# Splitting each key/value head's preparation: tiles 0–7 ahead of the group, tiles 8–15 beside its first query tiles, with new row buffers and semaphore counts

A Trainium2 kernel in raw Bass, reviewed for correctness before it was run.

## The reference

~~~python
import numpy as np
import jax
import jax.numpy as jnp
def _softmax(x, axis=-1):
    return jax.nn.softmax(x, axis=axis)
def _gelu(x):
    return jax.nn.gelu(x, approximate=True)
def _silu(x):
    return jax.nn.silu(x)
def _sigmoid(x):
    return jax.nn.sigmoid(x)
def _layernorm(x, axis=-1, eps=1e-05):
    m = jnp.mean(x, axis=axis, keepdims=True)
    v = jnp.var(x, axis=axis, keepdims=True)
    return (x - m) / jnp.sqrt(v + eps)
def _scatter_add(tgt, idx, src, axis=0):
    return tgt.at[idx].add(src)
def _segment_sum(src, seg, n):
    return jax.ops.segment_sum(src, seg, n)
kernel_name = 'mk_seq_preln_d1_jaxref_r8_d4477a'
def setup_inputs(seed: int=0):
    np.random.seed(seed)
    _w = jnp.asarray
    def _L0_attn_setup():
        import jax, jax.numpy as jnp
        import numpy as np
        HIDDEN = 256
        NUM_HEADS = 16
        NUM_KV_HEADS = 4
        HEAD_DIM = 128
        EPS = 1e-06
        B, S = (2, 256)
        def rms_norm(x, weight, eps=EPS):
            var = jnp.mean(jnp.square(x.astype(jnp.float32)), axis=-1, keepdims=True)
            xn = x.astype(jnp.float32) * jax.lax.rsqrt(var + eps)
            return weight * xn
        key = jax.random.key(seed)
        ks = jax.random.split(key, 5)
        sc_in = 1.0 / np.sqrt(HIDDEN)
        sc_o = 1.0 / np.sqrt(NUM_HEADS * HEAD_DIM)
        x = jax.random.normal(ks[0], (B, S, HIDDEN), dtype=jnp.float32)
        Wq = jax.random.normal(ks[1], (HIDDEN, NUM_HEADS * HEAD_DIM), dtype=jnp.float32) * sc_in
        Wk = jax.random.normal(ks[2], (HIDDEN, NUM_KV_HEADS * HEAD_DIM), dtype=jnp.float32) * sc_in
        Wv = jax.random.normal(ks[3], (HIDDEN, NUM_KV_HEADS * HEAD_DIM), dtype=jnp.float32) * sc_in
        Wo = jax.random.normal(ks[4], (NUM_HEADS * HEAD_DIM, HIDDEN), dtype=jnp.float32) * sc_o
        gq = jnp.ones((HEAD_DIM,), dtype=jnp.float32)
        gk = jnp.ones((HEAD_DIM,), dtype=jnp.float32)
        return {'x': x, 'Wq': Wq, 'Wk': Wk, 'Wv': Wv, 'Wo': Wo, 'gq': gq, 'gk': gk}
    _L0_attn_in = _L0_attn_setup()
    def _L0_ffn_setup():
        import jax, jax.numpy as jnp
        import numpy as np
        HIDDEN = 256
        INTER = 704
        B, S = (2, 256)
        def _ternary(key, shape):
            return jax.random.randint(key, shape, -1, 2).astype(jnp.float32)
        key = jax.random.key(seed)
        ks = jax.random.split(key, 7)
        x = jax.random.normal(ks[0], (B, S, HIDDEN), dtype=jnp.float32)
        gate_w = _ternary(ks[1], (INTER, HIDDEN))
        up_w = _ternary(ks[2], (INTER, HIDDEN))
        down_w = _ternary(ks[3], (HIDDEN, INTER))
        gate_s = jax.random.uniform(ks[4], (INTER,), minval=0.01, maxval=0.1, dtype=jnp.float32)
        up_s = jax.random.uniform(ks[5], (INTER,), minval=0.01, maxval=0.1, dtype=jnp.float32)
        down_s = jax.random.uniform(ks[6], (HIDDEN,), minval=0.01, maxval=0.1, dtype=jnp.float32)
        return {'x': x, 'gate_w': gate_w, 'up_w': up_w, 'down_w': down_w, 'gate_s': gate_s, 'up_s': up_s, 'down_s': down_s}
    _L0_ffn_in = _L0_ffn_setup()
    _d = {'L0_attn_x': _L0_attn_in['x'], 'L0_attn_Wq': _L0_attn_in['Wq'], 'L0_attn_Wk': _L0_attn_in['Wk'], 'L0_attn_Wv': _L0_attn_in['Wv'], 'L0_attn_Wo': _L0_attn_in['Wo'], 'L0_attn_gq': _L0_attn_in['gq'], 'L0_attn_gk': _L0_attn_in['gk'], 'L0_ffn_gate_w': _L0_ffn_in['gate_w'], 'L0_ffn_up_w': _L0_ffn_in['up_w'], 'L0_ffn_down_w': _L0_ffn_in['down_w'], 'L0_ffn_gate_s': _L0_ffn_in['gate_s'], 'L0_ffn_up_s': _L0_ffn_in['up_s'], 'L0_ffn_down_s': _L0_ffn_in['down_s']}
    _x0 = _d['L0_attn_x']
    _d['L0_attn_x'] = jax.random.normal(jax.random.fold_in(jax.random.key(seed), 1), (1, 2048, 256), dtype=_x0.dtype)
    del _x0
    return _d
def reference(L0_attn_x, L0_attn_Wq, L0_attn_Wk, L0_attn_Wv, L0_attn_Wo, L0_attn_gq, L0_attn_gk, L0_ffn_gate_w, L0_ffn_up_w, L0_ffn_down_w, L0_ffn_gate_s, L0_ffn_up_s, L0_ffn_down_s):
    def _L0_attn_ref(x, Wq, Wk, Wv, Wo, gq, gk):
        import jax, jax.numpy as jnp
        import numpy as np
        HIDDEN = 256
        NUM_HEADS = 16
        NUM_KV_HEADS = 4
        HEAD_DIM = 128
        EPS = 1e-06
        B, S = (2, 256)
        def rms_norm(x, weight, eps=EPS):
            var = jnp.mean(jnp.square(x.astype(jnp.float32)), axis=-1, keepdims=True)
            xn = x.astype(jnp.float32) * jax.lax.rsqrt(var + eps)
            return weight * xn
        Bx, Sx, _ = x.shape
        H, KV, D = (NUM_HEADS, NUM_KV_HEADS, HEAD_DIM)
        q = rms_norm((x @ Wq).reshape(Bx, Sx, H, D), gq)
        k = rms_norm((x @ Wk).reshape(Bx, Sx, KV, D), gk)
        v = (x @ Wv).reshape(Bx, Sx, KV, D)
        n_rep = H // KV
        k = jnp.repeat(k, n_rep, axis=2)
        v = jnp.repeat(v, n_rep, axis=2)
        scale = D ** (-0.5)
        attn = jnp.einsum('bqhd,bkhd->bhqk', q, k) * scale
        causal = jnp.tril(jnp.ones((Sx, Sx), dtype=bool))
        attn = jnp.where(causal, attn, -jnp.inf)
        attn = jax.nn.softmax(attn, axis=-1)
        out = jnp.einsum('bhqk,bkhd->bqhd', attn, v).reshape(Bx, Sx, H * D)
        return out @ Wo
    def _L0_ffn_ref(x, gate_w, up_w, down_w, gate_s, up_s, down_s):
        import jax, jax.numpy as jnp
        import numpy as np
        HIDDEN = 256
        INTER = 704
        B, S = (2, 256)
        def _ternary(key, shape):
            return jax.random.randint(key, shape, -1, 2).astype(jnp.float32)
        b, s, h = x.shape
        xf = x.reshape(b * s, h)
        g = jnp.einsum('th,ih->ti', xf, gate_w) * gate_s
        u = jnp.einsum('th,ih->ti', xf, up_w) * up_s
        hdn = jax.nn.silu(g) * u
        out = jnp.einsum('ti,hi->th', hdn, down_w) * down_s
        return out.reshape(b, s, -1)
    x = L0_attn_x
    x = x + _L0_attn_ref(_layernorm(x, axis=-1), L0_attn_Wq, L0_attn_Wk, L0_attn_Wv, L0_attn_Wo, L0_attn_gq, L0_attn_gk)
    x = x + _L0_ffn_ref(_layernorm(x, axis=-1), L0_ffn_gate_w, L0_ffn_up_w, L0_ffn_down_w, L0_ffn_gate_s, L0_ffn_up_s, L0_ffn_down_s)
    return x
_drawn_inputs = setup_inputs
def setup_inputs(seed=0):
    import zlib
    import numpy as np
    out = dict(_drawn_inputs(seed))
    spreads = {'L0_attn_gq': (1.0, 0.6), 'L0_attn_gk': (1.0, 0.6)}
    factors = {}
    for name, (base, spread) in spreads.items():
        noise = np.random.default_rng([zlib.crc32(name.encode()), seed]).standard_normal(out[name].shape)
        drawn = base * np.exp(spread * noise) if base else spread * noise
        out[name] = jnp.asarray(drawn.astype(out[name].dtype))
    for name, factor in factors.items():
        out[name] = (out[name] * factor).astype(out[name].dtype)
    return out
~~~

## The kernel before

This version passed the check below.

Parts that the change does not touch are left out, as marked.

~~~python
from contextlib import ExitStack
import concourse.bass as bass
from concourse import mybir
fp32 = mybir.dt.float32
fp32r = mybir.dt.float32r
bf16 = mybir.dt.bfloat16
ALU = mybir.AluOpType
ACT = mybir.ActivationFunctionType
AX = mybir.AxisListType
P = 128
ROWS = 2048
HID = 256
HEADS = 16
GROUPS = 4
GH = HEADS // GROUPS
D = 128
INTER = 704
BANK = 512
RMS_EPS = 1e-6
LN_EPS = 1e-5
MASKED = -1e30
NT = ROWS // P
CT = HID // P
QW = GH * D
MT = -(-INTER // P)
IPAD = MT * P
CHUNK = BANK
NCH = ROWS // CHUNK
TPC = CHUNK // P
PAIRS = NT // 2
LAG = 2
TBANKS = 3
PBUFS = 4
MINI = 3
TWO = [0 if i < MINI else (i + 1) // 4 + 1 for i in range(NT)]
WQ0, WKV0, WO0 = 0, CT * QW, CT * QW + CT * 2 * D
WCOLS = WO0 + GH * HID
W_PARTS = ((WKV0, WO0), (WQ0, WKV0), (WO0, WCOLS))
def score_blocks(i):
    n = (i + 1) * P
    return [(b, min(BANK, n - b)) for b in range(0, n, BANK)]
def normalised(i, h):
    n = i + 1
    if h < GH - 1 or i < MINI:
        return [(0, n)]
    return [(0, TWO[i]), (TWO[i], n)]
def quarter(n, h):
    return range(n * h // GH, n * (h + 1) // GH)
def first_steps():
    def stats(c):
        return [("stats", 4 * c, 4 * c + 4), ("root", 4 * c, 4 * c + 4)]
    def chunk(kind, c, size=4):
        return [(kind, t) for t in range(size * c, size * (c + 1))]
    steps = stats(0) + stats(1) + chunk("norm", 0) + stats(2) + chunk("norm", 1) + chunk("nT", 0, 2)
    steps += [("split", 0), ("split", 1)] + stats(3) + chunk("norm", 2) + chunk("nT", 1, 2) + chunk("kv", 0)
    steps += chunk("norm", 3) + chunk("nT", 2, 2) + [("kn", 0)] + chunk("kv", 1) + [("kT", 0), ("v", 0)]
    steps += chunk("nT", 3, 2) + [("kn", 1)] + chunk("kv", 2) + [("kT", 1), ("v", 1)]
    steps += [("kn", 2), ("q", 0), ("q_square", 0)] + chunk("kv", 3) + [("kT", 2), ("kn", 3), ("v", 2), ("qT", 0), ("q_sums", 0)]
    return steps + [("q_scale", 0), ("kT", 3), ("v", 3)]
def next_head(j):
    if j < 0:
        return [("kv", t) for t in range(6)]
    steps = {0: [("kv", 6), ("kn", 0)], 1: [("kv", 7), ("split", 1)], 2: [("kv", 8), ("kT", 0)], 3: [("kv", 9), ("kn", 1)],
             4: [("kv", 10)], 5: [("kv", 11), ("kT", 1)], 6: [("q", 0), ("kn", 2), ("q_square", 0), ("v", 0)],
             7: [("kv", 12)], 8: [("kv", 13), ("kT", 2)], 9: [("kv", 14), ("q_sums", 0), ("q_scale", 0)],
             10: [("kv", 15), ("v", 1)], 12: [("kn", 3)], 14: [("v", 2)]}
    return steps.get(j, [])
def second_layernorm(j):
    if j < 0:
        return [("norm", t) for t in range(4, 8)] + [("nT", r) for r in range(4)] + [("pads",)]
    steps = []
    if j in (1, 2, 3, 4):
        steps.append(("norm", 7 + j))
    if j in (9, 11, 13):
        steps.append(("norm", NT - 4 + (j - 9) // 2))
    if j == 3:
        steps += [("stats", NT - 4, NT - 1), ("root", NT - 4, NT - 1)]
    due = {0: ("ffw", 6), 2: ("ffw", 7), 3: ("ffw", 8), 5: ("nT", 4), 6: ("nT", 5), 8: ("ffw", 0), 10: ("ffw", 1), 12: ("ffw", 2), 14: ("nT", 6)}
    return steps + ([due[j]] if j in due else [])
def group_steps(last):
    steps = [("q", 1), ("q_square", 1)]
    beside = second_layernorm if last else next_head
    products, projections = [], []
    def finish(unit):
        steps.extend(("wo", u) for u in projections)
        steps.extend(("pv",) + p for p in products)
        products.clear()
        steps.append(("outT", unit))
        projections[:] = [unit]
    for i in range(NT + 1):
        sums_head = 1 if i == 0 else 0
        for h in range(GH):
            scores = [("score", i, h, b) for b in range(len(score_blocks(i)))] if i < NT else []
            tiles = quarter(i, h)
            steps += scores
            if i == NT and h == 0:
                steps.append(("inv",))
                if last:
                    steps += [("norm", t) for t in range(4)]
            if i >= 2 and 0 in tiles:
                finish(i - 2)
            if i == NT and h == 0:
                steps += beside(-1)
            for j in tiles:
                steps.append(("pT", i - 1, j))
                if j >= 1 and projections:
                    steps.append(("wo", projections.pop()))
                products.append((i - 1, j))
                if len(products) > LAG:
                    steps.append(("pv",) + products.pop(0))
                if i == NT:
                    steps += beside(j)
            if h == 1 and i < NT - 2:
                steps.append(("q", i + 2))
            if h == sums_head and i < NT - 1:
                steps.append(("q_sums", i + 1))
            if h == 0 and i < NT - 1:
                steps.append(("qT", i + 1))
            if i < NT:
                steps.append(("end", i, h))
            if h == sums_head and i < NT - 1:
                steps.append(("q_scale", i + 1))
            if h == 1 and i < NT - 2:
                steps.append(("q_square", i + 2))
            if (i, h) == (NT - 1, 3) and not last:
                steps.append(("split", 0))
            if (i, h) == (0, 2):
                steps.append(("split", 2))
            if last and h == 3 and i < NT and i % 4 == 1 and i > 4:
                steps += [("stats", i - 5, i - 1), ("root", i - 5, i - 1)]
    finish(NT - 1)
    if last:
        steps += [("ffw", n) for n in (3, 4, 5)]
        steps += [("wo", NT - 1), ("stats", NT - 1, NT), ("root", NT - 1, NT), ("norm", NT - 1)]
        return steps + [("gate_up", 0, 0), ("nT", 7)]
    return steps + [("kT", 3), ("qT", 0), ("v", 3), ("wo", NT - 1)]
def scalar_steps(steps):
    out, exps = [], []
    for step in steps:
        if step[0] == "score":
            exps.append(step)
        elif step[0] in ("q", "end"):
            out += exps + [step]
            exps = []
        else:
            out.append(step)
            if step[0] in ("pT", "qT") and exps:
                out.append(exps.pop(0))
    return out
def numbered(steps, kinds):
    found = [s for s in steps if s[0] in kinds]
    return {s: n for n, s in enumerate(found)}, len(found)
class Part:
    def __init__(self, steps, before, looped=False):
        self.steps = steps
        self.before = before
        self.slot, slots = numbered(steps, ("kv", "q", "score"))
        self.tslot, tslots = numbered(steps, ("nT", "kT", "qT", "pT", "wo", "ffw"))
        self.hslot, hslots = numbered(steps, ("nT", "kT", "qT", "pT", "ffw"))
        self.last_counts = 1 + -tslots % TBANKS if looped else 1
        self.sizes = (slots, tslots + self.last_counts - 1, hslots)
        self.looped = looped
        self.layernorm = 0 if before[0] == 0 else 1
        self.roots = [s for s in steps if s[0] == "root"]
        self.roots_before = 4 * self.layernorm
    def root_number(self, t):
        return self.roots_before + 1 + [a <= t < b for _, a, b in self.roots].index(True)
    def number(self, which, found, step, g):
        at = self.before[which] + found[step]
        return g * self.sizes[which] + at if self.looped else at
    def slot_number(self, step, g):
        return self.number(0, self.slot, step, g)
    def t_number(self, step, g):
        return self.number(1, self.tslot, step, g)
    def h_number(self, step, g):
        return self.number(2, self.hslot, step, g)
    def after(self, times=1):
        return tuple(b + times * n for b, n in zip(self.before, self.sizes))
def block_kernel(nc, x, Wq, Wk, Wv, Wo, gq, gk, gate_w, up_w, down_w, gate_s, up_s, down_s, out):
# ... lines 180 to 182 left out
    T_END = final.after()[1]
# ... lines 184 to 189 left out
    with ctx:
        def sb(name, shape, dt):
            return ctx.enter_context(nc.sbuf_tensor(name, shape, dt))
        def sem(name):
            return ctx.enter_context(nc.semaphore(name))
# ... lines 195 to 222 left out
        gain = sb("gain", [P, 1], fp32)
        k_ssq = sb("k_ssq", [P, NT], fp32)
        k_var = sb("k_var", [P, NT], fp32)
        k_rstd = sb("k_rstd", [P, NT], fp32)
        q_ssq = sb("q_ssq", [P, 2, GH], fp32)
        q_var = sb("q_var", [P, 2, GH], fp32)
        q_scale = sb("q_scale", [P, 2, GH], fp32)
        q_scale_neg = sb("q_scale_neg", [P, 2, GH], fp32)
        block_max = sb("block_max", [P, 2, GH, 4], fp32)
# ... lines 232 to 234 left out
        row_sum = sb("row_sum", [P, 2, GH], fp32)
        row_inv = sb("row_inv", [P, 2, GH], fp32)
        gate_half = sb("gate_half", [P, MT], fp32)
        gate_col = sb("gate_col", [P, MT], fp32)
        up_col = sb("up_col", [P, MT], fp32)
        down_row = sb("down_row", [P, HID], fp32)
        odd = probs[1][:, :, :].rearrange("p h n -> p (h n)")
        ff = odd[:, 0:8 * CHUNK].rearrange("p (k a n) -> p k a n", k=4, a=2)
        ff_tanh, ff_gate, ff_part, ff_hidden = (ff[:, k, :, :] for k in range(4))
        y_part = odd[:, 8 * CHUNK:8 * CHUNK + TPC * HID].rearrange("p (t n) -> p t n", n=HID)
        even = probs[0][:, :, :].rearrange("p h n -> p (h n)")
        rows = even[:, 0:NT * HID].rearrange("p (t c) -> p t c", c=HID)
        kv_rows = rows
        rest = even[:, NT * HID:]
        squares = rest[:, 0:NT * D].rearrange("p (t d) -> p t d", d=D)
        gate_raw = rest[:, 0:MT * HID].rearrange("p (m c) -> p m c", c=HID)
        up_raw = rest[:, MT * HID:2 * MT * HID].rearrange("p (m c) -> p m c", c=HID)
        down_raw = w_raw[:, 0:CT * IPAD].rearrange("p (r i) -> p r i", i=IPAD)
        ffw = [(kT_hi, kT_lo), (v_hi, v_lo), (w_hi, w_lo)]
        slot_bank = [ctx.enter_context(nc.psum_tensor(f"slot{n}", [P, BANK], fp32)) for n in range(4)]
        tslot_bank = [ctx.enter_context(nc.psum_tensor(f"tslot{n}", [P, BANK], fp32)) for n in range(TBANKS)]
        outT_bank = ctx.enter_context(nc.psum_tensor("outT", [P, BANK], fp32))
        down_bank = tslot_bank + [outT_bank]
        x_in = [sem(f"x_in{c}") for c in range(4)]
        gains_in = sem("gains_in")
        ff_scales_in = sem("ff_scales_in")
        ffw_in = sem("ffw_in")
# ... lines 262 to 276 left out
        slot_full = sem("slot_full")
        slot_free = sem("slot_free")
        t_full = sem("t_full")
        t_hi = sem("t_hi")
        t_free = sem("t_free")
        k_var_done = sem("k_var_done")
        k_rstd_ready = sem("k_rstd_ready")
        k_normed = sem("k_normed")
        v_hi_done = sem("v_hi_done")
        v_ready = sem("v_ready")
        q_sqr_done = sem("q_sqr_done")
        q_ssq_done = sem("q_ssq_done")
# ... lines 289 to 312 left out
        def _(sp):
# ... lines 314 to 334 left out
            sp.dma_start(down_raw[:, :, 0:INTER], down_w.rearrange("(r p) i -> p r i", p=P)).then_inc(ffw_in, 16)
            sp.wait_ge(t_full, final.t_number(("pT", NT - 2, NT - 2), None) + 1)
            full = MT - 1
            for src, dst in ((gate_w, gate_raw), (up_w, up_raw)):
                sp.dma_start(dst[:, 0:full, :], src[0:full * P, :].rearrange("(m p) c -> p m c", p=P)).then_inc(ffw_in, 16)
                sp.dma_start(dst[0:INTER - full * P, full, :], src[full * P:INTER, :]).then_inc(ffw_in, 16)
            with sp.Fori(0, NCH) as k:
                outv = out[0].rearrange("(k t p) c -> k p t c", p=P, t=TPC)
                for t in range(TPC):
                    sp.wait_ge(y_ready, k * TPC + t + 1)
                    sp.dma_start(outv[bass.ds(k, 1), :, t, :].rearrange("k p c -> (k p) c"),
                                 x1[:, bass.ds(k * (TPC * HID) + t * HID, HID)]).then_inc(y_out, 16)
            sp.wait_ge(y_out, 16 * NT)
        @block.gpsimd
        def _(pool):
# ... lines 350 to 370 left out
            def query_square(part, g, i):
                wait_for(slot_free, 4 + part.slot_number(("q", i), g) + 1)
                nc.gpsimd.tensor_tensor(q_sqr[:, :], q_rows[:, :], q_rows[:, :], ALU.mult).then_inc(q_sqr_done, 1)
            def query_scale(g, i):
# ... lines 375 to 378 left out
                wait_for(q_var_done, g * NT + i + 1)
                nc.gpsimd.tensor_tensor(q_scale[:, a, :], q_var[:, a, :], half_neg[:, 0:GH], ALU.pow).then_inc(q_root_done, 1)
                wait_for(q_root_done, g * NT + i + 1)
                nc.gpsimd.tensor_scalar(q_scale_neg[:, a, :], q_scale[:, a, :], -1.0, 1.0,
                                        ALU.mult, ALU.mult).then_inc(q_scale_ready, 1)
            def run(part, g):
                for step in part.steps:
                    if step[0] == "root":
                        layernorm_root(part, step)
                    elif step[0] == "kn":
                        c = step[1]
                        t = slice(4 * c, 4 * c + 4)
                        wait_for(slot_free, 4 + part.slot_number(("kv", 4 * c + 3), g) + 1)
                        nc.gpsimd.tensor_scalar(k_var[:, t], k_ssq[:, t], 1.0 / D, RMS_EPS,
                                                ALU.mult, ALU.add).then_inc(k_var_done, 1)
                        wait_for(k_var_done, (g + 1) * 4 + c + 1)
                        nc.gpsimd.tensor_tensor(k_rstd[:, t], k_var[:, t], half_neg[:, t], ALU.pow).then_inc(k_rstd_ready, 1)
                    elif step[0] == "q_square":
                        query_square(part, g, step[1])
                    elif step[0] == "q_scale":
                        query_scale(g if step[1] else g + 1, step[1])
                    elif step[0] == "end":
                        _, i, h = step
                        wait_for(inv_ready, g * NT * GH + i * GH + h + 1)
                        for a, b in normalised(i, h):
                            row = probs[i % 2][:, h, a * P:b * P]
                            nc.gpsimd.tensor_scalar(row, row, row_inv[:, i % 2, h:h + 1], 1.0,
                                                    ALU.mult, ALU.mult).then_inc(probs_ready, 1)
            run(first, -1)
            with pool.Fori(0, GROUPS - 1) as g:
                run(middle, g)
            run(final, GROUPS - 1)
        @block.scalar
        def _(act):
            act.sem_inc(slot_free, 4)
            act.sem_inc(gate_read, 2)
            for dst, src in ((gain_q, gq), (gain_k, gk)):
# ... lines 416 to 424 left out
            def run(part, g):
                for step in scalar_steps(part.steps):
# ... lines 427 to 429 left out
                    elif step in part.tslot:
                        bank = tslot_bank[part.t_number(step, 0) % TBANKS]
                        tslot_filled = part.t_number(step, g) + 1
                    if step[0] == "split":
                        n = step[1]
                        if n < 2:
                            act.wait_ge(wkvq_in, 48 * (g + 1) + 48)
                        else:
                            act.wait_ge(wo_in, 16 * g + 16)
                        a, b = W_PARTS[n]
                        nc.scalar.activation(w_hi[:, a:b], w_raw[:, a:b], ACT.Copy).then_inc(w_hi_done, 1)
                    elif step[0] == "nT":
                        r = step[1]
                        act.wait_ge(t_full, tslot_filled)
                        nc.scalar.activation(normT_hi[:, :, 2 * r * P:2 * (r + 1) * P],
                                             bank[:, :].rearrange("p (c n) -> p c n", c=CT), ACT.Copy).then_inc(t_hi, 1)
                    elif step[0] == "kv":
                        t = step[1]
                        act.wait_ge(slot_full, slot_filled)
                        nc.scalar.activation(squares[:, t, :], bank[:, 0:D], ACT.Square, accum_out=k_ssq[:, t:t + 1])
                        nc.scalar.activation(kv_rows[:, t, :], bank[:, 0:2 * D], ACT.Copy).then_inc(slot_free, 1)
                    elif step[0] == "kT":
                        c = step[1]
                        act.wait_ge(t_full, tslot_filled)
                        nc.scalar.activation(kT_hi[:, c * BANK:(c + 1) * BANK], bank[:, :],
                                             ACT.Copy, scale=gain[:, 0:1]).then_inc(t_hi, 1)
                    elif step[0] == "v":
                        c = step[1]
                        if part is not first:
                            act.wait_ge(pv_done, PBUFS + g * pvs + pv[("pv", NT - 1, 4 * c + 3)] + 1)
                        act.wait_ge(slot_free, 4 + part.slot_number(("kv", 4 * c + 3), g) + 1)
                        nc.scalar.activation(v_hi[:, 4 * c * D:(4 * c + 4) * D].rearrange("p (t d) -> p t d", d=D),
                                             kv_rows[:, 4 * c:4 * c + 4, D:2 * D], ACT.Copy).then_inc(v_hi_done, 1)
                    elif step[0] == "q":
                        i = step[1]
                        if i or part is not first:
                            act.wait_ge(q_ssq_done, g * NT + (i or NT))
                        act.wait_ge(slot_full, slot_filled)
                        nc.scalar.activation(q_rows[:, :], bank[:, :], ACT.Copy).then_inc(slot_free, 1)
                    elif step[0] == "qT":
                        act.wait_ge(t_full, tslot_filled)
                        nc.scalar.activation(qT_hi[:, step[1] % 2, :], bank[:, :], ACT.Copy).then_inc(t_hi, 1)
                    elif step[0] == "score":
                        _, i, h, b = step
                        start, width = score_blocks(i)[b]
                        if b == 0:
                            act.wait_ge(bias_ready, g * NT * GH + i * GH + h + 1)
                        nc.scalar.activation(probs[i % 2][:, h, start:start + width], bank[:, 0:width], ACT.Exp,
                                             bias=bias[:, i % 2, h:h + 1], scale=q_scale[:, i % 2, h:h + 1],
                                             accum_out=block_sum[:, i % 2, h, b:b + 1]).then_inc(slot_free, 1)
                    elif step[0] == "pT":
                        n = pv[("pv",) + step[1:]]
                        act.wait_ge(t_full, tslot_filled)
                        act.wait_ge(pv_done, g * pvs + n + 1)
                        nc.scalar.activation(pT_hi[:, n % PBUFS, :], bank[:, :], ACT.Copy).then_inc(t_hi, 1)
                    elif step[0] == "outT":
                        i = step[1]
                        act.wait_ge(pv_done, PBUFS + g * pvs + pv[("pv", i, i)] + 1)
                        nc.scalar.activation(outT_hi[:, :], outT_bank[:, :], ACT.Copy).then_inc(out_hi, 1)
                    elif step[0] == "ffw":
                        n = step[1]
# ... lines 491 to 493 left out
                        if n // (MT // 2) < 2:
                            dst = hi[:, 0:CT * IPAD].rearrange("p (c i) -> p c i", c=CT)[:, :, 2 * m * P:2 * (m + 1) * P]
                            src = src.rearrange("p (c n) -> p c n", c=CT)
                        else:
                            dst = hi[:, m * BANK:(m + 1) * BANK]
                        nc.scalar.activation(dst, src, ACT.Copy).then_inc(t_hi, 1)
            run(first, -1)
            with act.Fori(0, GROUPS - 1) as g:
                run(middle, g)
            run(final, GROUPS - 1)
            with act.Fori(0, NCH) as k:
                for m in range(MT):
# ... lines 506 to 512 left out
                    act.wait_ge(down_step, k * MT + m + 1)
                    nc.scalar.activation(pT_hi[:, a, :], ff_hidden[:, a, :], ACT.Copy).then_inc(ff_hi, 1)
        @block.vector
        def _(dve):
# ... lines 517 to 529 left out
            def row_total(part, g, i, h):
                a, nb = i % 2, len(score_blocks(i))
                dve.wait_ge(slot_free, 4 + part.slot_number(("score", i, h, nb - 1), g) + 1)
                if nb > 1:
                    nc.vector.reduce_sum(row_sum[:, a, h:h + 1], block_sum[:, a, h, 0:nb], AX.X).then_inc(sum_done, 1)
# ... lines 535 to 541 left out
            def run(part, g):
                rows_due = []
                for step in part.steps:
                    if step in part.slot:
                        bank = slot_bank[part.slot_number(step, 0) % 4]
                    elif step in part.tslot:
                        bank = tslot_bank[part.t_number(step, 0) % TBANKS]
                        if step[0] != "wo":
                            dve.wait_ge(t_hi, part.h_number(step, g) + 1)
                    if step[0] == "split":
                        n = step[1]
                        a, b = W_PARTS[n]
                        dve.wait_ge(w_hi_done, 3 * g + (n + 1 if n == 2 else n + 4))
                        nc.vector.tensor_tensor(w_lo[:, a:b], w_raw[:, a:b], w_hi[:, a:b].bitcast(fp32),
                                                ALU.subtract).then_inc(w_split, 1)
                    elif step[0] == "stats":
                        tiles = range(step[1], step[2])
                        if part is first:
                            dve.wait_ge(x_in[step[1] // 4], 16)
                        else:
                            dve.wait_ge(t_free, TBANKS + part.t_number(("wo", tiles[-1]), g) + 1)
                        for t in tiles:
                            nc.vector.bn_stats(bn[:, t, :], x1[:, t * HID:(t + 1) * HID]).then_inc(bn_done, 1)
                        for t in tiles:
                            dve.wait_ge(bn_done, part.layernorm * NT + t + 1)
                            nc.vector.bn_aggr(mean_var[:, t, :], bn[:, t, :]).then_inc(aggr_done, 1)
                    elif step[0] == "norm":
                        t = step[1]
                        dve.wait_ge(rstd_ready, part.root_number(t))
                        nc.vector.tensor_scalar(rows[:, t, :], x1[:, t * HID:(t + 1) * HID], mean_var[:, t, 0:1],
                                                rstd[:, t:t + 1], ALU.subtract, ALU.mult).then_inc(norm_ready, 1)
                    elif step[0] == "nT":
                        cols = slice(2 * step[1] * P, 2 * (step[1] + 1) * P)
                        nc.vector.tensor_tensor(normT_lo[:, :, cols], bank[:, :].rearrange("p (c n) -> p c n", c=CT),
                                                normT_hi[:, :, cols].bitcast(fp32), ALU.subtract).then_inc(t_free, 1)
                    elif step[0] == "kn":
                        c = step[1]
                        dve.wait_ge(k_rstd_ready, 4 * g + 4 + c + 1)
                        for t in range(4 * c, 4 * c + 4):
                            nc.vector.tensor_scalar(kv_rows[:, t, 0:D], kv_rows[:, t, 0:D], k_rstd[:, t:t + 1], None,
                                                    ALU.mult).then_inc(k_normed, 1)
                    elif step[0] == "v":
                        c = step[1]
                        dve.wait_ge(v_hi_done, 4 * g + 4 + c + 1)
                        cols = slice(4 * c * D, (4 * c + 4) * D)
                        nc.vector.tensor_tensor(v_lo[:, cols].rearrange("p (t d) -> p t d", d=D),
                                                kv_rows[:, 4 * c:4 * c + 4, D:2 * D],
                                                v_hi[:, cols].bitcast(fp32).rearrange("p (t d) -> p t d", d=D),
                                                ALU.subtract).then_inc(v_ready, 1)
                    elif step[0] == "kT":
                        c = step[1]
                        nc.vector.scalar_tensor_tensor(out=kT_lo[:, c * BANK:(c + 1) * BANK],
                                                       in0=bank[:, :], scalar=gain[:, 0:1],
                                                       in1=kT_hi[:, c * BANK:(c + 1) * BANK].bitcast(fp32),
                                                       op0=ALU.mult, op1=ALU.subtract).then_inc(t_free, 1)
                    elif step[0] == "qT":
                        a = step[1] % 2
                        nc.vector.tensor_tensor(qT_lo[:, a, :], bank[:, :],
                                                qT_hi[:, a, :].bitcast(fp32), ALU.subtract).then_inc(t_free, 1)
                    elif step[0] == "score":
# ... lines 602 to 604 left out
                        nc.vector.tensor_reduce(block_max[:, a, h, b:b + 1], bank[:, 0:blocks[b][1]],
                                                AX.X, ALU.max).then_inc(max_done, 1)
                        if b == (0 if h == 0 else len(blocks) - 1) and rows_due:
                            row_total(part, g, *rows_due[0])
                            if b < len(blocks) - 1:
                                row_inverse(g, *rows_due.pop())
                        if b == len(blocks) - 1:
# ... lines 612 to 615 left out
                            nc.vector.tensor_scalar(scaled_max[:, a, h, 0:len(blocks)], block_max[:, a, h, 0:len(blocks)],
                                                    q_scale_neg[:, a, h:h + 1], None, ALU.mult, ALU.min,
                                                    accum_out=bias[:, a, h:h + 1]).then_inc(bias_ready, 1)
                            if rows_due:
                                row_inverse(g, *rows_due.pop())
                            rows_due.append((i, h))
                    elif step[0] == "inv":
                        row_total(part, g, *rows_due[0])
# ... lines 624 to 633 left out
                    elif step[0] == "wo":
# ... lines 635 to 637 left out
                        nc.vector.tensor_tensor(x1[:, cols], bank[:, 0:HID], x1[:, cols],
                                                ALU.add).then_inc(t_free, part.last_counts if i == NT - 1 else 1)
                    elif step[0] == "q_sums":
                        query_sums(g + 1 if step[1] == 0 else g, step[1])
# ... lines 642 to 659 left out
            dve.wait_ge(ff_scales_in, 16 * 5)
            nc.vector.tensor_scalar(gate_half[:, :], gate_col[:, :], 0.5, None, ALU.mult).then_inc(gains_ready, 1)
            with dve.Fori(0, GROUPS - 1) as g:
                run(middle, g)
# ... lines 664 to 696 left out
        def _(pe):
            pe.sem_inc(pv_done, PBUFS)
            pe.sem_inc(down_step, 2)
            def product3(bank, hi_l, lo_l, hi_r, lo_r, start, stop, masked=None):
                for n, (l, r) in enumerate(((hi_l, hi_r), (lo_l, hi_r), (hi_l, lo_r))):
                    last = nc.tensor.matmul(bank, l, r, start=start and n == 0, stop=stop and n == 2)
# ... lines 703 to 716 left out
            def run(part, g):
                for step in part.steps:
# ... lines 719 to 721 left out
                    elif step in part.tslot:
                        bank = tslot_bank[part.t_number(step, 0) % TBANKS]
                        tslot_waits = part.t_number(step, g) + 1
                    if step[0] in ("kv", "q"):
                        t = step[1]
                        if step[0] == "kv" and part is first:
                            pe.wait_ge(t_free, TBANKS + part.t_number(("nT", t // 2), g) + 1)
                        if t == 0:
                            pe.wait_ge(w_split, 3 * g + (5 if step[0] == "kv" else 6))
                        pe.wait_ge(slot_free, slot_waits)
                        at, width = (WKV0, 2 * D) if step[0] == "kv" else (WQ0, QW)
                        for c in range(CT):
                            w = slice(at + c * width, at + (c + 1) * width)
# ... lines 735 to 737 left out
                        last.then_inc(slot_full, 1)
                    elif step[0] == "nT":
                        r = step[1]
                        pe.wait_ge(norm_ready, part.layernorm * NT + 2 * r + 2)
                        pe.wait_ge(t_free, tslot_waits)
                        for c in range(CT):
                            for t in range(2):
                                at = (2 * c + t) * P
                                last = nc.tensor.transpose(bank[:, at:at + P], rows[:, 2 * r + t, c * P:(c + 1) * P], ident[:, :])
                        last.then_inc(t_full, 1)
                    elif step[0] in ("kT", "qT", "pT"):
                        if step[0] == "kT":
                            pe.wait_ge(k_normed, g * NT + NT + 4 * step[1] + 4)
                            tiles = [kv_rows[:, 4 * step[1] + t, 0:D] for t in range(4)]
                        elif step[0] == "qT":
                            pe.wait_ge(slot_free, 4 + part.slot_number(("q", step[1]), g) + 1)
                            tiles = [q_rows[:, h * D:(h + 1) * D] for h in range(GH)]
                        else:
                            _, i, j = step
                            if j in (0, *TWO[i:i + 1]):
                                done = sum(len(normalised(u, h)) for u in range(i + 1) for h in range(GH))
                                pe.wait_ge(probs_ready, g * normalised_count + done - (j == 0 and len(normalised(i, GH - 1)) > 1))
                            tiles = [probs[i % 2][:, h, j * P:(j + 1) * P] for h in range(GH)]
                        pe.wait_ge(t_free, tslot_waits)
                        for n, tile in enumerate(tiles):
                            last = nc.tensor.transpose(bank[:, n * P:(n + 1) * P], tile, ident[:, :])
                        last.then_inc(t_full, 1)
                    elif step[0] == "score":
                        _, i, h, b = step
                        start, width = score_blocks(i)[b]
                        diagonal = start + width == (i + 1) * P
                        if h == 0 and b == 0:
                            if i:
                                pe.wait_ge(t_free, TBANKS + part.t_number(("qT", i), g) + 1)
                            else:
                                pe.wait_ge(v_ready, 4 * g + 4)
                        q = slice(h * D, (h + 1) * D)
                        cols = slice(start, start + max(width, 2 * P))
                        pe.wait_ge(slot_free, slot_waits)
                        product3(bank[:, 0:max(width, 2 * P)], qT_hi[:, i % 2, q], qT_lo[:, i % 2, q],
                                 kT_hi[:, cols], kT_lo[:, cols], start=True, stop=True,
                                 masked=bank[:, width - P:width] if diagonal else None).then_inc(slot_full, 1)
                    elif step[0] == "pv":
                        _, i, j = step
                        n = pv[step]
                        if j == 0:
                            pe.wait_ge(out_ready, g * NT + i + 1)
                        pe.wait_ge(t_free, TBANKS + part.t_number(("pT", i, j), g) + 1)
                        product3(outT_bank[:, :], v_hi[:, j * D:(j + 1) * D], v_lo[:, j * D:(j + 1) * D],
                                 pT_hi[:, n % PBUFS, :], pT_lo[:, n % PBUFS, :], start=(j == 0), stop=(j == i)).then_inc(pv_done, 1)
                    elif step[0] == "wo":
                        i = step[1]
                        if i == 0:
# ... lines 791 to 793 left out
                        for h in range(GH):
                            o = slice(h * D, (h + 1) * D)
                            w = slice(WO0 + h * HID, WO0 + (h + 1) * HID)
                            last = product3(bank[:, 0:HID], outT_hi[:, o], outT_lo[:, o],
                                            w_hi[:, w], w_lo[:, w], start=(h == 0), stop=(h == GH - 1))
                        last.then_inc(t_full, part.last_counts if i == NT - 1 else 1)
                    elif step[0] == "gate_up":
                        pe.wait_ge(t_free, TBANKS + part.t_number(("ffw", 5), g) + 1)
# ... lines 802 to 847 left out
_INS = ["L0_attn_x", "L0_attn_Wq", "L0_attn_Wk", "L0_attn_Wv", "L0_attn_Wo", "L0_attn_gq", "L0_attn_gk",
        "L0_ffn_gate_w", "L0_ffn_up_w", "L0_ffn_down_w", "L0_ffn_gate_s", "L0_ffn_up_s", "L0_ffn_down_s"]
_OUT = ((1, ROWS, HID), "float32")
def kernel(**inputs):
# ... lines 852 to 857 left out
    for name in _INS:
        a = _np.ascontiguousarray(inputs[name])
        arrays[f"in_{name}_dram"] = a
        args.append(nc.dram_tensor(f"in_{name}_dram", a.shape, _mybir.dt.from_np(a.dtype), kind="ExternalInput").ap())
    args.append(nc.dram_tensor("out_dram", _OUT[0], _mybir.dt.from_np(_np.dtype(_OUT[1])), kind="ExternalOutput").ap())
# ... lines 863 to 866 left out
~~~

## The change

Causal attention does not read keys and values 8–15 until query tile 8. The change therefore prepares only the first half of a head before its group begins and spreads the second half over query tiles 0–2 through `BESIDE_FIRST`. This shortens the opening part and the tail of each group, where little other work runs. The late rows and squares go into the unused upper halves of `probs[1]`, and `owner` gives each step the group its counts belong to.

~~~diff
--- before.py
+++ after.py
@@ -53,19 +53,22 @@
         return [(kind, t) for t in range(size * c, size * (c + 1))]
     steps = stats(0) + stats(1) + chunk("norm", 0) + stats(2) + chunk("norm", 1) + chunk("nT", 0, 2)
     steps += [("split", 0), ("split", 1)] + stats(3) + chunk("norm", 2) + chunk("nT", 1, 2) + chunk("kv", 0)
     steps += chunk("norm", 3) + chunk("nT", 2, 2) + [("kn", 0)] + chunk("kv", 1) + [("kT", 0), ("v", 0)]
-    steps += chunk("nT", 3, 2) + [("kn", 1)] + chunk("kv", 2) + [("kT", 1), ("v", 1)]
-    steps += [("kn", 2), ("q", 0), ("q_square", 0)] + chunk("kv", 3) + [("kT", 2), ("kn", 3), ("v", 2), ("qT", 0), ("q_sums", 0)]
-    return steps + [("q_scale", 0), ("kT", 3), ("v", 3)]
+    steps += [("q", 0), ("q_square", 0)] + chunk("nT", 3, 2) + [("kn", 1), ("qT", 0), ("q_sums", 0), ("q_scale", 0)]
+    return steps + [("kT", 1), ("v", 1)]
+def owner(step, g):
+    tiles_per_step = 1 if step[0] == "kv" else 4
+    return g if step[1] * tiles_per_step >= NT // 2 else g + 1
 def next_head(j):
     if j < 0:
         return [("kv", t) for t in range(6)]
-    steps = {0: [("kv", 6), ("kn", 0)], 1: [("kv", 7), ("split", 1)], 2: [("kv", 8), ("kT", 0)], 3: [("kv", 9), ("kn", 1)],
-             4: [("kv", 10)], 5: [("kv", 11), ("kT", 1)], 6: [("q", 0), ("kn", 2), ("q_square", 0), ("v", 0)],
-             7: [("kv", 12)], 8: [("kv", 13), ("kT", 2)], 9: [("kv", 14), ("q_sums", 0), ("q_scale", 0)],
-             10: [("kv", 15), ("v", 1)], 12: [("kn", 3)], 14: [("v", 2)]}
+    steps = {0: [("kv", 6), ("kn", 0)], 1: [("kv", 7), ("split", 1)], 2: [("kT", 0)], 3: [("kn", 1)], 5: [("kT", 1)],
+             6: [("q", 0), ("q_square", 0), ("v", 0)], 9: [("q_sums", 0), ("q_scale", 0)]}
     return steps.get(j, [])
+BESIDE_FIRST = {(0, 0): [("kv", 8)], (0, 1): [("kv", 9)], (0, 2): [("kv", 10), ("split", 2)], (0, 3): [("kv", 11)],
+                (1, 0): [("kv", 12), ("kn", 2)], (1, 1): [("kv", 13), ("kT", 2)], (1, 2): [("kv", 14), ("v", 2)],
+                (1, 3): [("kv", 15)], (2, 0): [("kn", 3)], (2, 2): [("kT", 3), ("v", 3)]}
 def second_layernorm(j):
     if j < 0:
         return [("norm", t) for t in range(4, 8)] + [("nT", r) for r in range(4)] + [("pads",)]
     steps = []
@@ -123,18 +126,17 @@
             if h == 1 and i < NT - 2:
                 steps.append(("q_square", i + 2))
             if (i, h) == (NT - 1, 3) and not last:
                 steps.append(("split", 0))
-            if (i, h) == (0, 2):
-                steps.append(("split", 2))
+            steps += BESIDE_FIRST.get((i, h), [])
             if last and h == 3 and i < NT and i % 4 == 1 and i > 4:
                 steps += [("stats", i - 5, i - 1), ("root", i - 5, i - 1)]
     finish(NT - 1)
     if last:
         steps += [("ffw", n) for n in (3, 4, 5)]
         steps += [("wo", NT - 1), ("stats", NT - 1, NT), ("root", NT - 1, NT), ("norm", NT - 1)]
         return steps + [("gate_up", 0, 0), ("nT", 7)]
-    return steps + [("kT", 3), ("qT", 0), ("v", 3), ("wo", NT - 1)]
+    return steps + [("qT", 0), ("v", 1), ("wo", NT - 1)]
 def scalar_steps(steps):
     out, exps = [], []
     for step in steps:
         if step[0] == "score":
@@ -243,11 +245,13 @@
         ff_tanh, ff_gate, ff_part, ff_hidden = (ff[:, k, :, :] for k in range(4))
         y_part = odd[:, 8 * CHUNK:8 * CHUNK + TPC * HID].rearrange("p (t n) -> p t n", n=HID)
         even = probs[0][:, :, :].rearrange("p h n -> p (h n)")
         rows = even[:, 0:NT * HID].rearrange("p (t c) -> p t c", c=HID)
-        kv_rows = rows
+        kv_rows = [rows[:, 0:4, :], rows[:, 4:8, :]]
+        kv_rows += [odd[:, h * NT * P + NT * P // 2:(h + 1) * NT * P].rearrange("p (t c) -> p t c", c=HID) for h in range(2)]
         rest = even[:, NT * HID:]
-        squares = rest[:, 0:NT * D].rearrange("p (t d) -> p t d", d=D)
+        squares = [rest[:, t * D:(t + 1) * D] for t in range(NT // 2)]
+        squares += [odd[:, 2 * NT * P + NT * P // 2 + t * D:2 * NT * P + NT * P // 2 + (t + 1) * D] for t in range(NT // 2)]
         gate_raw = rest[:, 0:MT * HID].rearrange("p (m c) -> p m c", c=HID)
         up_raw = rest[:, MT * HID:2 * MT * HID].rearrange("p (m c) -> p m c", c=HID)
         down_raw = w_raw[:, 0:CT * IPAD].rearrange("p (r i) -> p r i", i=IPAD)
         ffw = [(kT_hi, kT_lo), (v_hi, v_lo), (w_hi, w_lo)]
@@ -390,9 +394,9 @@
                         t = slice(4 * c, 4 * c + 4)
                         wait_for(slot_free, 4 + part.slot_number(("kv", 4 * c + 3), g) + 1)
                         nc.gpsimd.tensor_scalar(k_var[:, t], k_ssq[:, t], 1.0 / D, RMS_EPS,
                                                 ALU.mult, ALU.add).then_inc(k_var_done, 1)
-                        wait_for(k_var_done, (g + 1) * 4 + c + 1)
+                        wait_for(k_var_done, owner(step, g) * 4 + c + 1)
                         nc.gpsimd.tensor_tensor(k_rstd[:, t], k_var[:, t], half_neg[:, t], ALU.pow).then_inc(k_rstd_ready, 1)
                     elif step[0] == "q_square":
                         query_square(part, g, step[1])
                     elif step[0] == "q_scale":
@@ -445,22 +449,22 @@
                                              bank[:, :].rearrange("p (c n) -> p c n", c=CT), ACT.Copy).then_inc(t_hi, 1)
                     elif step[0] == "kv":
                         t = step[1]
                         act.wait_ge(slot_full, slot_filled)
-                        nc.scalar.activation(squares[:, t, :], bank[:, 0:D], ACT.Square, accum_out=k_ssq[:, t:t + 1])
-                        nc.scalar.activation(kv_rows[:, t, :], bank[:, 0:2 * D], ACT.Copy).then_inc(slot_free, 1)
+                        nc.scalar.activation(squares[t], bank[:, 0:D], ACT.Square, accum_out=k_ssq[:, t:t + 1])
+                        nc.scalar.activation(kv_rows[t // 4][:, t % 4, :], bank[:, 0:2 * D], ACT.Copy).then_inc(slot_free, 1)
                     elif step[0] == "kT":
                         c = step[1]
                         act.wait_ge(t_full, tslot_filled)
                         nc.scalar.activation(kT_hi[:, c * BANK:(c + 1) * BANK], bank[:, :],
                                              ACT.Copy, scale=gain[:, 0:1]).then_inc(t_hi, 1)
                     elif step[0] == "v":
                         c = step[1]
-                        if part is not first:
+                        if part is not first and 4 * c < NT // 2:
                             act.wait_ge(pv_done, PBUFS + g * pvs + pv[("pv", NT - 1, 4 * c + 3)] + 1)
                         act.wait_ge(slot_free, 4 + part.slot_number(("kv", 4 * c + 3), g) + 1)
                         nc.scalar.activation(v_hi[:, 4 * c * D:(4 * c + 4) * D].rearrange("p (t d) -> p t d", d=D),
-                                             kv_rows[:, 4 * c:4 * c + 4, D:2 * D], ACT.Copy).then_inc(v_hi_done, 1)
+                                             kv_rows[c][:, :, D:2 * D], ACT.Copy).then_inc(v_hi_done, 1)
                     elif step[0] == "q":
                         i = step[1]
                         if i or part is not first:
                             act.wait_ge(q_ssq_done, g * NT + (i or NT))
@@ -575,18 +579,18 @@
                         nc.vector.tensor_tensor(normT_lo[:, :, cols], bank[:, :].rearrange("p (c n) -> p c n", c=CT),
                                                 normT_hi[:, :, cols].bitcast(fp32), ALU.subtract).then_inc(t_free, 1)
                     elif step[0] == "kn":
                         c = step[1]
-                        dve.wait_ge(k_rstd_ready, 4 * g + 4 + c + 1)
+                        dve.wait_ge(k_rstd_ready, 4 * owner(step, g) + c + 1)
                         for t in range(4 * c, 4 * c + 4):
-                            nc.vector.tensor_scalar(kv_rows[:, t, 0:D], kv_rows[:, t, 0:D], k_rstd[:, t:t + 1], None,
+                            nc.vector.tensor_scalar(kv_rows[c][:, t % 4, 0:D], kv_rows[c][:, t % 4, 0:D], k_rstd[:, t:t + 1], None,
                                                     ALU.mult).then_inc(k_normed, 1)
                     elif step[0] == "v":
                         c = step[1]
-                        dve.wait_ge(v_hi_done, 4 * g + 4 + c + 1)
+                        dve.wait_ge(v_hi_done, 4 * owner(step, g) + c + 1)
                         cols = slice(4 * c * D, (4 * c + 4) * D)
                         nc.vector.tensor_tensor(v_lo[:, cols].rearrange("p (t d) -> p t d", d=D),
-                                                kv_rows[:, 4 * c:4 * c + 4, D:2 * D],
+                                                kv_rows[c][:, :, D:2 * D],
                                                 v_hi[:, cols].bitcast(fp32).rearrange("p (t d) -> p t d", d=D),
                                                 ALU.subtract).then_inc(v_ready, 1)
                     elif step[0] == "kT":
                         c = step[1]
@@ -746,10 +750,10 @@
                                 last = nc.tensor.transpose(bank[:, at:at + P], rows[:, 2 * r + t, c * P:(c + 1) * P], ident[:, :])
                         last.then_inc(t_full, 1)
                     elif step[0] in ("kT", "qT", "pT"):
                         if step[0] == "kT":
-                            pe.wait_ge(k_normed, g * NT + NT + 4 * step[1] + 4)
-                            tiles = [kv_rows[:, 4 * step[1] + t, 0:D] for t in range(4)]
+                            pe.wait_ge(k_normed, owner(step, g) * NT + 4 * step[1] + 4)
+                            tiles = [kv_rows[step[1]][:, t, 0:D] for t in range(4)]
                         elif step[0] == "qT":
                             pe.wait_ge(slot_free, 4 + part.slot_number(("q", step[1]), g) + 1)
                             tiles = [q_rows[:, h * D:(h + 1) * D] for h in range(GH)]
                         else:
@@ -768,10 +772,10 @@
                         diagonal = start + width == (i + 1) * P
                         if h == 0 and b == 0:
                             if i:
                                 pe.wait_ge(t_free, TBANKS + part.t_number(("qT", i), g) + 1)
-                            else:
-                                pe.wait_ge(v_ready, 4 * g + 4)
+                            if i in (0, NT // 2):
+                                pe.wait_ge(v_ready, 4 * g + (4 if i else 2))
                         q = slice(h * D, (h + 1) * D)
                         cols = slice(start, start + max(width, 2 * P))
                         pe.wait_ge(slot_free, slot_waits)
                         product3(bank[:, 0:max(width, 2 * P)], qT_hi[:, i % 2, q], qT_lo[:, i % 2, q],
~~~

## The check

The check is the build for the chip, then a run in the instruction-level simulator with its race detector on. The run must end, and the outputs must be finite and agree with the reference within bounds. The ways it can end:

A. it passes
B. a data race: two accesses to the same memory (SBUF, PSUM or DRAM) that nothing orders, a PSUM bank conflict among them
C. a semaphore race: a wait that different increments can meet, or an increment or clear that is not ordered with a wait and can change what the wait sees
D. deadlock or hang: instructions wait on each other for ever, whether the build finds the cycle, the simulator stops, or the run times out
E. NaN or inf turns up in an output or on the way
F. wrong values: finite, but they differ from the reference by more than the check allows
G. a read of memory that was never written or still holds another tile's data, or an access out of bounds
H. the build refuses the kernel: no space, an operand or instruction that the hardware rules do not allow, or a check of the builder such as low-precision accumulation
I. the chip stops the program with an error

## The review, before the run

**Order across engines (least trusted: `kn` in `BESIDE_FIRST`).** Every engine but SP walks `part.steps` in order; only ScalarE reorders, and only its exps. `kn` is a two-engine step. GpSimd computes `k_rstd`, and VectorE then waits on it with `dve.wait_ge(k_rstd_ready, 4 * owner(step, g) + c + 1)`.

Before the change, `kn` ran only in the first part or after the `("inv",)` step, when no row inverse was outstanding. Now `(1, 0): [("kv", 12), ("kn", 2)]` is appended after `("end", 1, 0)`.

GpSimd's order at (1, 0) is `end(1,0)`, `q_scale(2)`, `kn 2`. Its `end` blocks on `wait_for(inv_ready, g * NT * GH + i * GH + h + 1)`, which is 5 in group 0.

VectorE produces row inverses one head late:
- In `score(1,0,0)` it pops (0,3), which brings `inv_ready` to 4, and then runs `rows_due.append((i, h))`.
- The inverse for (1,0) is issued only inside `score(1,1,0)`.
- Between those two steps VectorE meets `q_sums(2)`, `qT(2)` and then `kn 2`, where it needs `k_rstd_ready` ≥ 3.

The first part left `k_rstd_ready` at 2, from chunks 0 and 1. The third increment is GpSimd's `kn 2`, which sits behind `end(1,0)`. GpSimd waits for `inv_ready` 5, which VectorE gives only after its `kn 2`; VectorE waits for `k_rstd_ready` 3, which GpSimd gives only after `end(1,0)`. This is a cycle on the first trip, whatever the timing. TensorE then stops at `kT 2`, which needs `k_normed` ≥ 12. `kn 3` at (2, 0) has the same shape.

The neighbouring steps do not close such a cycle. `q_scale(i+1)` also follows `end(i,0)`, but VectorE needs it only at `score(i+1,0)`, after the inverse has been issued. `q_square(2)` follows `end(0,1)`, which `score(0,2)` satisfies before `q_sums(2)`.

**Progress up to that point.** The first part has no `end` on GpSimd, so `kn 0` and `kn 1` are free to run. At i = 0, `BESIDE_FIRST` adds only `kv` and `split`, so VectorE gets through all four heads.

**Counts.** Per group, `k_var_done`, `k_rstd_ready` and `v_hi_done` give 4 each and `k_normed` gives 16. `owner` maps chunks 0–1 to g+1 and chunks 2–3 to g, which matches the order of increments. `v_ready` at i = 0 needs 4g+2 and at i = 8 needs 4g+4; both are right.

**Rings.**
- The middle part still has 16 `kv`, 16 `q` and 160 score slots. That is 192, a multiple of 4.
- The first part drops from 17 slots to 9 and the final part grows from 175 to 183, so the total is kept. The two `kT` transposes move the same way.
- `wo(15)` is still the last transpose-bank step of the loop.
- New `kv` steps come after `end`, when `scalar_steps` has flushed its exps, so ScalarE frees slots in TensorE's order.

**Buffers.**
- Late rows occupy columns 1024–2047 of heads 0 and 1 of `probs[1]`, and late squares the same columns of head 2. Odd query tiles reach column 1024 only at i = 9, after the `v_ready` wait at i = 8.
- The previous group's `pT(15, j)` reads precede `kv 8` on TensorE, and ScalarE writes only after `slot_full`.
- `v` 2 and 3 may drop the `pv_done` wait, because the `kv` products follow the old `pv` products on TensorE.
- `kv` 8–15 in group 0 read `normT` after `score(0,0)`, whose `v_ready` wait follows the last `nT` subtraction on VectorE.
- KV weights are replaced only at (15, 3), after `kv 15`.

**Shapes and numerics.** The new views keep [128, 4, 256] rows and [128, 128] squares. Score width at i = 8 reads keys 1024–1279, all in chunk 2. The arithmetic is unchanged.

Everything closes except the `kn` order. The helpers left out would have to make GpSimd's waits non-blocking to break the cycle, which is implausible.

Chances: A 3%, B 2%, C 1%, D 91%, E 0.5%, F 1%, G 0.5%, H 0.5%, I 0.5%.

Forecast: D.

## The result

The version deadlocked.

~~~text
DeadlockException: Deadlock detected!
simulate(): machine quiescent with 12 timeline(s) still parked — deadlock:
  core 0 I-14109: parked on SemWait { wait: SyncWait { sync_type: semaphore, id: 121, ant_name: Some("w_split"), wait_mode: sem_ge_reg, wait_value: None, wait_reg: Some("SP_tmp_67") }, receive_overhead_ns: 0 }
  core 0 I-1442: parked on DeviceAcquire { device: Engine { engine: Activation, component: WAIT_STAGE }, role: OTHER, parts: DeviceParts { mask: 65535, mode: 0 } }
  core 0 I-1442: parked on SemWait { wait: SyncWait { sync_type: semaphore, id: 138, ant_name: Some("bias_ready"), wait_mode: sem_ge_reg, wait_value: None, wait_reg: Some("Activation_tmp_1439") }, receive_overhead_ns: 8 }
  core 0 I-1444: parked on DeviceAcquire { device: Engine { engine: Activation, component: WAIT_STAGE }, role: OTHER, parts: DeviceParts { mask: 65535, mode: 0 } }
  core 0 I-275: parked on SemWait { wait: SyncWait { sync_type: semaphore, id: 140, ant_name: Some("inv_ready"), wait_mode: sem_ge_reg, wait_value: None, wait_reg: Some("Pool_tmp_272") }, receive_overhead_ns: 8 }
  core 0 I-4113: parked on SemWait { wait: SyncWait { sync_type: semaphore, id: 128, ant_name: Some("k_rstd_ready"), wait_mode: sem_ge_reg, wait_value: None, wait_reg: Some("DVE_tmp_4110") }, receive_overhead_ns: 7 }
  core 0 I-4114: parked on DeviceAcquire { device: Engine { engine: DVE, component: WAIT_STAGE }, role: OTHER, parts: DeviceParts { mask: 65535, mode: 0 } }
  core 0 I-4115: parked on DeviceAcquire { device: Engine { engine: DVE, component: WAIT_STAGE }, role: OTHER, parts: DeviceParts { mask: 65535, mode: 0 } }
  core 0 I-4116: parked on DeviceAcquire { device: Engine { engine: DVE, component: WAIT_STAGE }, role: OTHER, parts: DeviceParts { mask: 65535, mode: 0 } }
  core 0 I-4118: parked on DeviceAcquire { device: Engine { engine: DVE, component: WAIT_STAGE }, role: OTHER, parts: DeviceParts { mask: 65535, mode: 0 } }
  core 0 I-4120: parked on DeviceAcquire { device: Engine { engine: DVE, component: WAIT_STAGE }, role: OTHER, parts: DeviceParts { mask: 65535, mode: 0 } }
  core 0 I-7839: parked on SemWait { wait: SyncWait { sync_type: semaphore, id: 129, ant_name: Some("k_normed"), wait_mode: sem_ge_reg, wait_value: None, wait_reg: Some("PE_tmp_7835") }, receive_overhead_ns: 12 }
  Core 0: DVE waits for PL, PL waits for DVE.
  The program has branches, so an instruction said to be still to come may never run.
[cut]
~~~

## The repair

A later version passed the same check. Against the failing version:

~~~diff
--- before.py
+++ after.py
@@ -113,27 +113,28 @@
                     steps.append(("pv",) + products.pop(0))
                 if i == NT:
                     steps += beside(j)
             if h == 1 and i < NT - 2:
                 steps.append(("q", i + 2))
             if h == sums_head and i < NT - 1:
                 steps.append(("q_sums", i + 1))
             if h == 0 and i < NT - 1:
                 steps.append(("qT", i + 1))
+            steps += [s for s in BESIDE_FIRST.get((i, h), []) if s[0] == "kn"]
             if i < NT:
                 steps.append(("end", i, h))
             if h == sums_head and i < NT - 1:
                 steps.append(("q_scale", i + 1))
             if h == 1 and i < NT - 2:
                 steps.append(("q_square", i + 2))
             if (i, h) == (NT - 1, 3) and not last:
                 steps.append(("split", 0))
-            steps += BESIDE_FIRST.get((i, h), [])
+            steps += [s for s in BESIDE_FIRST.get((i, h), []) if s[0] != "kn"]
             if last and h == 3 and i < NT and i % 4 == 1 and i > 4:
                 steps += [("stats", i - 5, i - 1), ("root", i - 5, i - 1)]
     finish(NT - 1)
     if last:
         steps += [("ffw", n) for n in (3, 4, 5)]
         steps += [("wo", NT - 1), ("stats", NT - 1, NT), ("root", NT - 1, NT), ("norm", NT - 1)]
         return steps + [("gate_up", 0, 0), ("nT", 7)]
     return steps + [("qT", 0), ("v", 1), ("wo", NT - 1)]
 def scalar_steps(steps):
~~~

## Which parts matter

Each of these was run through the same check:

- only the part of the repair at lines 122 to 122 (from `if i < NT:`) of the failing version: failed with a data race ("RaceCondition: Single-core race (core 0) / READ(probs_odd) without proper synchronization with prior op WRITE(probs_odd) which is DVE instruction #96, but this READ is only synchronized with DVE instructions through #93. / Prior Instruction I-4137 : DVE TensorScalarPtr wait:S[k_rstd_ready]>=R[DVE_tmp_4134] out=[dt.float32@probs_odd_set+1024:[[8192, 128], [1, 128]]] in=[dt.float32@probs_odd_set+1024:[[8192, 128], [1, 128]], dt.float32@k_rstd_set+8:[[16, 128], [1, 1]]] op0=AluOpType.mult reverse0=False op1=AluOpType.bypass reverse1=False apply_transpose=Fa")
- only the part of the repair at lines 130 to 130 (from `steps += BESIDE_FIRST.get((i, h), [])`) of the failing version: deadlocked, as before

## Why

The fault is the place where `steps += BESIDE_FIRST.get((i, h), [])` puts `("kn", 2)` and `("kn", 3)`. This line appends them after `steps.append(("end", i, h))`, and GpSimd, VectorE and TensorE walk that list strictly in order.

A `kn` step runs on two engines. GpSimd computes `k_rstd` and increments `k_rstd_ready`. VectorE then stops at `dve.wait_ge(k_rstd_ready, 4 * owner(step, g) + c + 1)`.

The code order at query tile 1, head 0, first loop trip (g = 0) is as follows.

- **VectorE:** `score(1,0,0)`, which issues the inverse for (0,3) and ends with `rows_due.append((i, h))`; then `q_sums(2)`, `qT(2)`, `kn 2`; then `score(1,1,0)`, inside which the inverse for (1,0) is issued.
- **GpSimd:** `end(1,0)`, `q_scale(2)`, `kn 2`.

At `end(1,0)` GpSimd runs `wait_for(inv_ready, g * NT * GH + i * GH + h + 1)`, which needs 5. VectorE has issued four inverses, and the fifth lies behind its own `kn 2`. At `kn 2` VectorE needs `k_rstd_ready` ≥ 3. The first part made 2, and the third increment lies behind GpSimd's `end(1,0)`. Neither engine can move, whatever the timing.

The tool message shows this pair. Pool is parked on `inv_ready`, DVE on `k_rstd_ready`, and the summary reads "DVE waits for PL, PL waits for DVE."

The other parked engines follow from it:
- TensorE on `k_normed` fits `kT 2`, which needs 12 where the first part gave 8.
- ScalarE on `bias_ready` fits an exp whose score step VectorE has not reached.
- SP on `w_split` would fit a weight split that lies further on; SP's waits on it are not printed.

The repair needs both of its changes.

- **The line before `end`** inserts the `kn` steps there. GpSimd then meets `kn 2` after `end(0,3)`, and that `end` needs only 4 inverses. VectorE supplies the fourth in `score(1,0,0)`, before its own `kn 2`. The same holds for `kn 3` at (2,0), after `end(1,3)`. The cycle is gone from the order itself, so this is a cure.
- **The filtered line after `end`** keeps `kn` from being listed a second time.

The partial runs agree:
- With only the first line, the run gets past the first `kn 2`, but each `kn` of `BESIDE_FIRST` appears twice. VectorE's second `kn 2` passes at once, because the count is already met. It reads and rescales the row in place with no wait that covers the first `kn 2`'s write of it. The race names a write to `probs_odd` at column 1024 scaled by `k_rstd` column 8, which is tile 8. That the unordered reader is VectorE's own second `kn 2` is inferred, because the printed message is cut before it.
- With only the second line, `kn 2` and `kn 3` are in no list. By the code, `k_normed` would stay at 8 and `kT 2` would wait for ever. That run's message is not printed, so this is inferred. It would be a hang for want of a producer, not the original cycle.

The new `kv_rows` and `squares` views, `owner`, the split `v_ready` wait and the shortened first part are not at fault. They stand unchanged in the version that passed.

The message prints no wait values, so that the stop is at `kn 2` on the first trip rests on the count above. The bodies of `wait_for` and `row_inverse` are left out of the printed code.

## On a chip

It would hang on a chip as well: each engine follows its own stream and neither of the two semaphore waits can ever be met, so the execute would end in a timeout. This rests on the code's order and on the Trainium skill's page "Debugging Trainium Hangs", which lists an unsatisfiable set of semaphore waits among the causes of kernel hangs; no chip run is shown.

## The review in hindsight

The review named the fault and the right letter. The deciding step was to treat `kn` as a step of two engines and write out each engine's order around it: "GpSimd's order at (1, 0) is `end(1,0)`, `q_scale(2)`, `kn 2`", set against VectorE's habit that "The inverse for (1,0) is issued only inside `score(1,1,0)`".

It then put numbers on both waits, 5 against 4 for `inv_ready` and 3 against 2 for `k_rstd_ready`. The tool's parked Pool and DVE waits are on these two semaphores, though it prints no values, and TensorE's predicted stop on `k_normed` appears too.

It also explained why the old placement was safe, and why `q_scale` and `q_square`, which likewise follow `end`, do not close the same cycle. That comparison isolates the delayed inverse as the missing condition. No real flaw shows: the buffer and count sections it cleared survive unchanged in the passing version.

## What to carry to other kernels

When a step that runs on two engines is moved within a shared step list, write out both engines' orders around the new place and see whether the producer sits behind a wait that the consumer feeds only later. Look hardest at work that an engine issues one step late, as the row inverse is here, because the list does not show where it really happens. When a step is moved, check that it leaves its old place: listed twice it raced here, and with the old entry dropped but no new one added the kernel still deadlocked.
